# A change to a kernel

A Trainium2 kernel in raw Bass for eight cores. Each change is traced through the code before it is run; then its result is given, and at the end why.

## The inputs

From the reference program:

~~~python
kernel_name = 'mk_seq_postln_d2_jaxref_r8_812db2'
~~~

The reference program's inputs, by name, type and shape, before any split over the cores:

~~~text
L0_attn_x: float32 [4, 512, 512]
L0_attn_wq: float32 [512, 4096]
L0_attn_wk: float32 [512, 1024]
L0_attn_wv: float32 [512, 1024]
L0_attn_wo: float32 [4096, 512]
L0_ffn_w12: float32 [1024, 512]
L0_ffn_b12: float32 [1024]
L0_ffn_w3: float32 [512, 512]
L0_ffn_b3: float32 [512]
L1_attn_w_attn: float32 [512, 1536]
L1_attn_b_attn: float32 [1536]
L1_attn_w_proj: float32 [512, 512]
L1_attn_b_proj: float32 [512]
L1_ffn_w12: float32 [1024, 512]
L1_ffn_b12: float32 [1024]
L1_ffn_w3: float32 [512, 512]
L1_ffn_b3: float32 [512]
~~~

## The kernel

This version passes the check below. Parts that the changes do not touch are left out, as marked.

~~~python
import numpy as np
import concourse.bass as bass
from concourse import mybir
from contextlib import ExitStack
P = 128
CORES = 8
BATCH, SEQ, HID = 4, 512, 512
SHARE = CORES // BATCH
TT = SEQ // P
HC = HID // P
GROUPS, QH, HD = 8, 4, 128
L0_SCALE = float(HD) ** -0.5
# ... lines 13 to 27 left out
for _g in range(2, GROUPS):
# ... lines 29 to 33 left out
SLOPES = ((2.0 ** (-2.0 ** (-(np.log2(H1) - 3)))) ** np.arange(1, H1 + 1, dtype=np.float32)).astype(np.float32)
# ... lines 35 to 37 left out
def build(nc, x, xT, weights, b12, b12_rows, battn, bias_rows, rope, mask0, rel, ident, headscale, out):
# ... lines 39 to 41 left out
    with ctx:
        def sb(name, shape, dt=f32):
            return ctx.enter_context(nc.sbuf_tensor(name, shape, dt))
        def sem(name):
            return ctx.enter_context(nc.semaphore(name))
# ... lines 47 to 60 left out
        work = sb("work", [P, 5, 512])
# ... lines 62 to 83 left out
        cos_t, sin_t = tables[:, 0:SEQ], tables[:, SEQ:2 * SEQ]
        mask_t = tables[:, 2 * SEQ:3 * SEQ].rearrange("p (a k) -> p a k", a=2)
        bv_row, q_raw = tables[:, 0:HID], tables[:, HID:HID + OWN]
        work_all = work[:, :, :].rearrange("p a k -> p (a k)")
# ... lines 88 to 99 left out
        bank = [ctx.enter_context(nc.psum_tensor(f"bank{i}", [P, 512], f32)) for i in range(8)]
        A, S, T, O = bank[0:2], bank[2:4], bank[4:6], bank[6:8]
        SC, PJ = bank[0:3], bank[3]
        s_ident = sem("identity_loaded")
        s_rope = sem("rotary_and_mask_loaded")
        s_const = sem("constants_loaded")
        s_rel = sem("distances_loaded")
        s_hb = sem("halved_bias_ready")
        s_x = sem("x_loaded")
        s_xraw = [sem(f"x_transposed_loaded{c}") for c in range(HC)]
        s_x0_h = sem("x_transposed_high_done")
        s_x0 = sem("x_transposed_ready")
        s_stage = [sem(f"stage_full{i}") for i in range(2)]
        s_high = sem("weights_high_done")
        s_high0 = sem("first_weights_high_done")
        s_split = [sem(f"weights_split{i}") for i in range(2)]
        s_bias = sem("bias_row_loaded")
        s_bv = sem("value_bias_row_loaded")
        s_biased = sem("residual_biased")
        s_store = sem("out_stored")
        s_ln = sem("layernorm_done")
        s_tr = sem("xT_bank_full")
# ... lines 122 to 136 stand in the diff
        s_q = sem("q_ready")
        s_vT = sem("vT_copied")
        s_v_h = sem("v_high_done")
        s_v = sem("v_ready")
        s_masked = sem("scores_masked")
        s_exp = sem("exp_done")
        s_recip = sem("reciprocals_ready")
        s_p = sem("probs_ready")
        s_pT_h = sem("pT_high_done")
        s_pT = sem("pT_ready")
        s_aT_h = sem("aT_high_done")
        s_aT = sem("aT_ready")
        s_wo_last = sem("last_out_bank_full")
        s_whole = sem("last_out_added")
        s_up = sem("ffn_up_bank_full")
        s_tanh = sem("ffn_tanh_done")
        s_g = sem("gated_done")
        s_g_h = sem("gated_high_done")
        s_gT = sem("gated_ready")
        s_down = sem("ffn_down_bank_full")
        s_added = sem("ffn_down_added")
# ... lines 158 to 194 left out
        LAST = GROUPS - 1
# ... lines 196 to 205 left out
        def after(eng, s, count):
            if count > 0:
                eng.wait_ge(s, count)
# ... lines 209 to 240 left out
        def _(sp):
            def load_half(name, i):
                m = LOAD_NO[name]
                cols = LOADS[m][2] // 2
                after(sp, s_split[i], m)
# ... lines 246 to 249 left out
            def load_bias(k, used):
                after(sp, s_biased, used)
                sp.dma_start(bias_t[:, :], bias_rows[k]).then_inc(s_bias, 16)
            def stack(c):
                def move(dst, src, r):
                    for i, part in enumerate(src):
                        to, rows = slice(PR * i, PR * (i + 1)), slice(PR * r, PR * (r + 1))
                        sp.dma_start(word(dst[to, r]), word(part[rows, :, :])).then_inc(s1_stack[c % 2][r], 16)
                k_h1, k_l1 = k1[c % 2]
                sp.wait_ge(s1_k, c + 1)
                after(sp, s1_s, CU * (c - 1))
                keys = k_stack[c % 2].rearrange("p r (a k) -> p r a k", a=2)
                ahead = 1 if c < 2 else PAIRS
                for r in range(ahead):
                    move(keys, (k_h1, k_l1, k_h1), r)
                sp.wait_ge(s1_q, 2 * c + 2)
                for r in range(PAIRS):
                    move(q_stack[c % 2], (q1_h, q1_h, q1_l), r)
                    if r + ahead < PAIRS:
                        move(keys, (k_h1, k_l1, k_h1), r + ahead)
# ... lines 270 to 278 left out
            for dst, src in ((cos_t, rope[0]), (sin_t, rope[1]), (mask_t, mask0)):
                sp.dma_start(dst, src).then_inc(s_rope, 16)
# ... lines 281 to 284 left out
            for dst, src in ((headscale_t[:, :, :], headscale), (battn_t[:, :], battn), (b12_t[:, :], b12)):
                sp.dma_start(dst, src).then_inc(s_const, 16)
# ... lines 287 to 290 left out
            sp.wait_ge(s_masked, 16 * GROUPS)
# ... lines 292 to 295 left out
            stack(0)
            load("proj1")
            load_bias(2, 6)
            stack(1)
            load("up1b")
            stack(2)
            load("down1")
            stack(3)
# ... lines 304 to 310 left out
        def _(pool):
            def split(name):
                m = LOAD_NO[name]
                for i in range(2):
                    key, part, src = split_parts(name, i)
                    pool.wait_ge(s_stage[i], 16 * m + 16)
                    pool.sem_inc(s_seen["pool"], 1)
                    nc.gpsimd.tensor_copy(w_h[key][:, part], src).then_inc(s_high, 1)
                    pool.wait_ge(s_high, 2 * (m - EARLY) + i + 1)
                    nc.gpsimd.tensor_tensor(w_l[key][:, part], src, word(w_h[key][:, part]), ALU.subtract) \
                        .then_inc(s_split[i], 1)
            def add_bias(k, transposed, tiles):
                pool.wait_ge(s_bias, 16 * k + 16)
                pool.wait_ge(s_tr, transposed)
                for t in tiles:
                    nc.gpsimd.tensor_tensor(xn[:, t, :], xn[:, t, :], bias_t[:, :], ALU.add).then_inc(s_biased, 1)
            def add_own_bias(i):
# ... lines 328 to 330 left out
                nc.gpsimd.tensor_tensor(xn[:, t, :], xn[:, t, :], bias_t[:, :], ALU.add).then_inc(s_biased, 1)
            for name, _, _ in LOADS[EARLY:LOAD_NO["query1"]]:
                if name[0] in "kqo" and name[-1] in "234567" and len(name) <= 3:
                    g = int(name[-1]) - 2
                    if name[0] == "k":
                        pool.wait_ge(s_a[0], 3 * g + 2)
                    elif name[0] == "q":
                        pool.wait_ge(s_a[1], 3 * g + 3)
                    else:
                        pool.wait_ge(s_o[1], 4 * g + 4)
                elif name in ("up0a", "up0b"):
                    pool.wait_ge(s_a[1], 3 * (LAST - (name == "up0a")) + 3)
                elif name == "down0":
                    pool.wait_ge(s_o[1], 4 * (LAST - 1) + 4)
                elif name == "key1":
                    pool.wait_ge(s_a[0], 3 * LAST + 2)
# ... lines 347 to 364 left out
            for i, t in enumerate(OWN_TILES):
                pool.wait_ge(s2_tr, 2 * i + 2)
                nc.gpsimd.tensor_tensor(xn[:, t, :], xn[:, t, :], bias_t[:, :], ALU.add).then_inc(s_biased, 1)
        def three(out_ap, ah, al, bh, bl, first=True, last=True, skip=False):
            nc.tensor.matmul(out_ap, ah, bh, start=first, stop=False, skip_group_check=skip)
            nc.tensor.matmul(out_ap, ah, bl, start=False, stop=False, skip_group_check=skip)
            return nc.tensor.matmul(out_ap, al, bh, start=False, stop=last, skip_group_check=skip)
        def project(out_ap, name, width, col, moving, each=None, chunks=range(HC)):
            key, off = slot_of(name)
            for c in chunks:
                if each:
                    each(c)
                a = off + c * width + col
                last = three(out_ap, w_h[key][:, a:a + P], w_l[key][:, a:a + P],
                             moving(xT_h, c), moving(xT_l, c), c == 0, c == HC - 1)
            return last
        def all_tokens(part, c):
            return part[:, c, :]
        def own_tokens(part, c):
            return part[:, c, :].rearrange("p (y a s) -> p y a s", y=2, a=4)[:, :, 0:4:3, :]
        def down(out_ap, name, lo, chunks=range(4)):
            key, _ = slot_of(name)
            for c in chunks:
                last = three(out_ap, aT_h[:, c, lo:lo + P], aT_l[:, c, lo:lo + P],
# ... lines 389 to 397 stand in the diff
            def weights_ready(name):
                for i in range(2):
                    pe.wait_ge(s_split[i], LOAD_NO[name] + 1)
            def transpose_x(ev):
                ln, tiles, _ = TRANSPOSES[ev]
                after(pe, s_xT, 2 * ev)
                for i, t in enumerate(tiles):
                    pe.wait_ge(s_ln, LN_DONE[ln] + i + 1)
                    for c in range(HC):
                        at = (c % 2) * 256 + i * P
                        last = nc.tensor.transpose(T[c // 2][:, at:at + P], xn[:, t, c * P:(c + 1) * P], ident_t[:, :])
                        if i == 1 and c % 2:
                            last.then_inc(s_tr, 1)
            def xT_chunk(ev):
                def each(c):
                    if c % 2 == 0:
                        pe.wait_ge(s_xT, 2 * ev + c // 2 + 1)
                return each
            def project_early(out_ap, name, width, moving, ev):
                w, _ = slot_of(name)
                for c in range(HC):
                    if c % 2 == 0:
                        pe.wait_ge(s_tr_h, 2 * ev + c // 2 + 1)
                    a = slice(c * width, c * width + P)
                    nc.tensor.matmul(out_ap, w_h[w][:, a], moving(xT_h, c), start=c == 0, stop=False)
                    nc.tensor.matmul(out_ap, w_l[w][:, a], moving(xT_h, c), start=False, stop=False)
                for c in range(HC):
                    xT_chunk(ev)(c)
                    nc.tensor.matmul(out_ap, w_h[w][:, c * width:c * width + P], moving(xT_l, c), start=False,
                                     stop=c == HC - 1)
            def l0_step(n):
                front, back = n < GROUPS, n > 0
                n1, p, pb = n - 1, n % 2, (n - 1) % 2
                def x_chunk(c):
                    pe.wait_ge(s_x0, c + 1)
                    pe.wait_ge(s_split[c // 2], 1)
                def q_chunk(c):
                    pe.wait_ge(s_split[c // 2], 2)
# ... lines 436 to 452 stand in the diff
                    pe.wait_ge(s_q, 4 * n + h + 1)
                    if h == 0:
                        pe.wait_ge(s_k, n + 1)
                    for i in range(TT):
                        if i % 2 == 0:
                            after(pe, s_s_free[i // 2], 4 * n + h)
                        lo = P if i == 0 else 0
                        k0 = (i - 1) * P + lo
                        last = three(S[i // 2][:, (i % 2) * 256 + lo:(i % 2) * 256 + 256],
                                     q_h[:, h % 2, i * P:(i + 1) * P], q_l[:, h % 2, i * P:(i + 1) * P],
                                     k_h[:, p, k0:(i + 1) * P], k_l[:, p, k0:(i + 1) * P])
                        if i % 2 == 1:
                            last.then_inc(s_s[i // 2], 1)
                def transposes(n, h):
                    if n == 0 and h == 0:
                        pe.wait_ge(s_ident, 16)
                    pe.wait_ge(s_p, 4 * n + h + 1)
                    for b in range(2):
                        after(pe, s_t_free[b], (5 * n + h + (h > 0)) if b == 0 else (4 * n + h))
                        for k, (i, j) in enumerate(T_BLOCKS[b]):
# ... lines 473 to 476 left out
                def v_transposes():
                    pe.wait_ge(s_vT, n + 1)
                    after(pe, s_t_free[0], 5 * n + 1)
                    for t in range(TT):
                        last = nc.tensor.transpose(T[0][:, t * P:(t + 1) * P], work[:, 4, t * P:(t + 1) * P],
                                                   ident_t[:, :])
                    last.then_inc(s_t[0], 1)
                def pv(n, h):
# ... lines 485 to 488 left out
                    after(pe, s_o_free[b], 4 * n + h // 2)
# ... lines 490 to 493 left out
                                     pT_h[:, h % 2, seg], pT_l[:, h % 2, seg], j == 0, j == 3, skip=True)
                    last.then_inc(s_o[b], 1)
                def wo_tile(t):
                    b = t % 2
                    if t == 0:
                        weights_ready(f"o{n1}")
                        pe.wait_ge(s_aT, 4 * n1 + 3)
                    after(pe, s_o_free[b], 4 * n1 + 2 + t // 2)
                    if t == 0:
                        down(O[b][:, :], f"o{n1}", 0, range(3))
                        pe.wait_ge(s_aT, 4 * n1 + 4)
                        down(O[b][:, :], f"o{n1}", 0, (3,)).then_inc(s_o[b], 1)
                    else:
                        down(O[b][:, :], f"o{n1}", t * P).then_inc(s_o[b], 1)
                def wo_last(t, chunks):
                    for c in chunks:
                        if t == 0:
                            pe.wait_ge(s_aT, 4 * n1 + c + 1)
                        last = down(bank[t][:, :], f"o{n1}", t * P, (c,))
                    if chunks[-1] == HC - 1:
                        last.then_inc(s_wo_last, 1)
# ... lines 515 to 529 stand in the diff
                    q(n, 0)
                if back:
                    transposes(n1, 3)
                    if not front:
                        wo_chunk(0)
# ... lines 535 to 547 stand in the diff
                    wo_chunk(2)
                    wo_chunk(3)
                    for t in HALF_TILES[1]:
                        wo_last(t, range(QH))
                elif back:
                    wo_tile(0)
                if front:
                    scores(1)
                    if not back:
                        q(n, 3)
                    transposes(n, 0)
                    if not back:
                        k(1)
                if back and front:
                    wo_tile(1)
                if front:
                    if back:
                        q(n, 3)
                    v_transposes()
                    scores(2)
                    if not back:
                        q(1, 0)
                if back and front:
                    wo_tile(2)
                if front:
                    transposes(n, 1)
                if back and n < LAST:
                    wo_tile(3)
                if front:
# ... lines 577 to 579 left out
                if front:
                    pv(n, 0)
                    if not back:
                        v(1)
                    transposes(n, 2)
            def ffn_up(f, ms):
# ... lines 586 to 588 left out
                for m in ms:
# ... lines 590 to 592 left out
                    after(pe, s_g, 4 * (f - 1) + m + 1)
# ... lines 594 to 598 left out
            def ffn_down(f, chunks):
# ... lines 600 to 602 left out
                after(pe, s_added, f)
# ... lines 604 to 627 left out
            def l1_keys(c, chunks):
                if chunks[0] == 0:
                    pe.wait_ge(s1_qraw, c)
                    after(pe, s1_aT, c - 2)
# ... lines 632 to 645 left out
            def l1_scores(u):
# ... lines 647 to 652 left out
                after(pe, s1_masked, u - 2)
# ... lines 654 to 658 left out
            def l1_transposes(u):
                pe.wait_ge(s1_exp, u + 1)
                after(pe, s1_pT[u % 2], u // 2)
# ... lines 662 to 667 left out
            def l1_pv(u):
# ... lines 669 to 672 left out
                if g == 0 or u == group_end(g - 1):
                    after(pe, s1_nat, g - 1)
# ... lines 675 to 722 left out
            def own_up(i, half, parts=(0, 1)):
# ... lines 724 to 728 left out
                after(pe, s2_add, (half + 1) * i)
# ... lines 730 to 759 left out
            for n in range(GROUPS + 1):
# ... lines 761 to 814 left out
            own_up(0, 1, (1,))
            own_up(1, 0)
            own_gated_transposes(0, 0)
            own_gated_transposes(0, 1)
            own_up(1, 1)
            own_down(0, range(2))
            own_gated_transposes(1, 0)
            own_down(0, range(2, HC))
            own_gated_transposes(1, 1)
            own_down(1, range(HC))
        @block.scalar
        def _(act):
            def copy(dst, src):
                return nc.scalar.activation(dst, src, ACT.Copy)
            def transpose_x(ev):
                lo = TRANSPOSES[ev][2]
                for b in range(2):
                    act.wait_ge(s_tr, 2 * ev + b + 1)
                    copy(xT_h[:, 2 * b:2 * b + 2, lo:lo + 256], T[b][:, :].rearrange("p (c s) -> p c s", c=2)) \
                        .then_inc(s_tr_h, 1)
# ... lines 835 to 858 stand in the diff
                        act.wait_ge(s_masked, 16 * n + 4 * h + i + 1)
                        col = (h % 2) * 4 + i
                        nc.scalar.activation(probs[:, h % 2, i, lo:256], probs[:, h % 2, i, lo:256], ACT.Exp,
                                             bias=negmax[:, col:col + 1], scale=-1.0,
                                             accum_out=sums[:, col:col + 1]).then_inc(s_exp, 1)
                def scale_probs(h):
                    act.wait_ge(s_recip, 4 * n + h + 1)
                    c0 = (h % 2) * 4
                    for i in range(TT):
                        pr = probs[:, h % 2, i, P if i == 0 else 0:256]
                        last = nc.scalar.activation(pr, pr, ACT.Copy, scale=recips[:, c0 + i:c0 + i + 1])
                    last.then_inc(s_p, 1)
                def pT_high(n, h):
                    for b in range(2):
                        act.wait_ge(s_t[b], (5 * n + 1 + h + (h > 0)) if b == 0 else (4 * n + h + 1))
                        w = len(T_BLOCKS[b]) * P
                        copy(pT_h[:, h % 2, b * 512:b * 512 + w], T[b][:, 0:w]).then_inc(s_pT_h, 1)
                def v_high():
                    act.wait_ge(s_t[0], 5 * n + 2)
                    copy(v_hl[:, p, 0, :, :], T[0][:, :].rearrange("p (t d) -> p t d", d=P)).then_inc(s_v_h, 1)
                def aT_high(n, h):
# ... lines 880 to 892 stand in the diff
                if back:
# ... lines 894 to 923 stand in the diff
                act.wait_ge(s_up, 4 * f + m + 1)
                after(act, s_g, 4 * f + m - 1)
                nc.scalar.activation(work[:, m % 2, 0:256], bank[m][:, 0:256], ACT.Tanh, scale=0.5,
                                     bias=hb12_t[:, m:m + 1]).then_inc(s_tanh, 1)
            def gated_high(f, m):
                lo = FFNS[f][1]
                act.wait_ge(s_g, 4 * f + m + 1)
                copy(aT_h[:, m, lo:lo + 256], work[:, 2 + m % 2, 0:256]).then_inc(s_g_h, 1)
            def gather_own(i):
                act.wait_ge(s_tr, 2 * (2 + i) + 2)
                t = OWN_TILES[i]
                copy(xn[64:P, t, :], xn[64:P, t + 1, :]).then_inc(s1_own, 1)
            def l1_k_high(c):
                for r in range(PAIRS):
                    after(act, s1_stack[c % 2][r], 96 * (c // 2))
                act.wait_ge(s1_kproj, c + 1)
                nc.scalar.activation(k1[c % 2][0], K_BANK[c][:, :].rearrange("p (a k) -> p a k", a=2), ACT.Identity,
                                     bias=battn_t[:, CH + c:CH + c + 1]).then_inc(s1_kh, 1)
            def l1_q_raw(c):
                act.wait_ge(s1_qproj, c + 1)
                after(act, s1_q, 2 * c)
                nc.scalar.activation(q_raw, Q_BANK1[c][:, 0:OWN], ACT.Identity,
                                     bias=battn_t[:, c:c + 1]).then_inc(s1_qraw, 1)
            def l1_q_high(c):
                for r in range(PAIRS):
                    after(act, s1_stack[(c - 1) % 2][r], 96 * ((c + 1) // 2))
# ... lines 950 to 961 left out
            def l1_pT(u):
                act.wait_ge(s1_t, u + 1)
                after(act, s1_pv, u - 2)
                copy(pT1[:, u % 3, :], T[0][:, :]).then_inc(s1_pT[0], 1)
            def l1_aT_high(c):
                act.wait_ge(s1_natT, c + 1)
                copy(aT_h[:, c, 0:OWN], PJ[:, OWN:2 * OWN]).then_inc(s1_aT_h, 1)
            def l1_last_aT_high(i):
                act.wait_ge(s1_natT, CH + i)
                copy(aT_h[:, CH - 1, i * P:(i + 1) * P], LAST_OUT_BANK[i][:, 0:P]).then_inc(s1_aT_h, 1)
            def own_xT_high(i):
                for b in range(2):
                    act.wait_ge(s2_tr, 2 * i + b + 1)
                    copy(xT_h[:, 2 * b:2 * b + 2, i * P:(i + 1) * P],
# ... lines 976 to 980 left out
            def own_gated_high(i, half):
                act.wait_ge(s2_gtr, 2 * i + half + 1)
                copy(aT_h[:, 2 * half:2 * half + 2, i * P:(i + 1) * P],
                     GT_BANK[i][half][:, 0:256].rearrange("p (c s) -> p c s", c=2)).then_inc(s2_g_h, 1)
            def first_weights_high(name, i):
                key, part, src = split_parts(name, i)
                act.wait_ge(s_stage[i], 16 * LOAD_NO[name] + 16)
                copy(w_h[key][:, part], src).then_inc(s_high0, 1)
            def x_high(c):
                act.wait_ge(s_xraw[c], 16)
                copy(xT_h[:, c, :], x_raw[:, c, :]).then_inc(s_x0_h, 1)
# ... lines 992 to 997 left out
            for n in range(GROUPS + 1):
# ... lines 999 to 1047 left out
            own_gated_high(0, 1)
            own_tanh(1, 0)
            own_gated_high(1, 0)
            own_tanh(1, 1)
            own_gated_high(1, 1)
        @block.vector
        def _(dve):
            count = [0]
            def link(ins):
                count[0] += 1
                ins.then_inc(c_dve, 1)
                dve.wait_ge(c_dve, count[0])
            def low(dst, src, high):
                return nc.vector.tensor_tensor(dst, src, word(high), ALU.subtract)
            def transpose_x(ev):
                lo = TRANSPOSES[ev][2]
                for b in range(2):
                    dve.wait_ge(s_tr_h, 2 * ev + b + 1)
                    low(xT_l[:, 2 * b:2 * b + 2, lo:lo + 256], T[b][:, :].rearrange("p (c s) -> p c s", c=2),
                        xT_h[:, 2 * b:2 * b + 2, lo:lo + 256]).then_inc(s_xT, 1)
            def l0_step(n):
# ... lines 1069 to 1088 stand in the diff
                        q = (item - 1) % 2
                        low(q_l[:, q, :], rot, q_h[:, q, :]).then_inc(s_q, 1)
                def mask(h):
                    for i in range(TT):
                        lo = P if i == 0 else 0
                        col = (h % 2) * 4 + i
                        if i % 2 == 0:
                            dve.wait_ge(s_s[i // 2], 4 * n + h + 1)
                            dve.sem_inc(s_seen["dve"], 1)
                        nc.vector.tensor_tensor_reduce(
                            out=probs[:, h % 2, i, lo:256], in0=S[i // 2][:, (i % 2) * 256 + lo:(i % 2) * 256 + 256],
                            in1=mask_t[:, i % 2, lo:256], scale=-L0_SCALE, scalar=BIG, op0=ALU.add, op1=ALU.min,
                            accum_out=negmax[:, col:col + 1]).then_inc(s_masked, 1)
                        if i % 2 == 1:
                            dve.wait_ge(s_masked, 16 * n + 4 * h + i + 1)
                            dve.sem_inc(s_s_free[i // 2], 1)
                def invert_sums(h):
                    c0 = (h % 2) * 4
                    dve.wait_ge(s_exp, 16 * n + 4 * h + 4)
                    nc.vector.reciprocal(recips[:, c0:c0 + 4], sums[:, c0:c0 + 4]).then_inc(s_recip, 1)
                def pT_low(n, h):
# ... lines 1110 to 1115 left out
                    dve.sem_inc(s_pT, 1)
                def v_low():
                    dve.wait_ge(s_v_h, n + 1)
                    low(v_hl[:, p, 1, :, :], T[0][:, :].rearrange("p (t d) -> p t d", d=P),
                        v_hl[:, p, 0, :, :]).then_inc(s_v, 1)
                    dve.wait_ge(s_v, n + 1)
                    dve.sem_inc(s_t_free[0], 1)
                def aT_low(n, h):
                    dve.wait_ge(s_aT_h, 4 * n + h + 1)
                    low(aT_l[:, h, :], O[h % 2][:, :], aT_h[:, h, :]).then_inc(s_aT, 1)
                    dve.wait_ge(s_aT, 4 * n + h + 1)
                    dve.sem_inc(s_o_free[h % 2], 1)
                def accumulate(t):
                    if n1 == 0 and t == 0:
                        dve.wait_ge(s_x, 16)
                    if n1 == LAST:
                        dve.wait_ge(s_wo_last, t + 1)
                        nc.vector.tensor_tensor(xn[:, t, :], bank[t][:, :], xn[:, t, :], ALU.add).then_inc(s_whole, 1)
                        return
                    dve.wait_ge(s_o[t % 2], 4 * n1 + 3 + t // 2)
                    nc.vector.tensor_tensor(xn[:, t, :], O[t % 2][:, :], xn[:, t, :], ALU.add) \
# ... lines 1137 to 1145 stand in the diff
                    pT_low(n1, 3)
                if front:
                    rot_low(n, 1)
                if back:
# ... lines 1150 to 1160 stand in the diff
                    rot_low(n, 3)
                    pT_low(n, 0)
                if back:
                    accumulate(0)
                if front:
                    invert_sums(1)
                if back:
                    accumulate(1)
                if front:
                    rotate(n, 4)
                    v_low()
                    rot_low(n, 4)
                    mask(2)
                    invert_sums(2)
                else:
                    dve.wait_ge(s_whole, 2)
                    layernorm(0)
                if back:
                    accumulate(2)
                if front:
                    pT_low(n, 1)
                if back and n != LAST:
                    accumulate(3)
                if front:
                    mask(3)
# ... lines 1186 to 1189 left out
                if front:
                    invert_sums(3)
                    if n == 0:
                        rot_low(1, 0)
                    aT_low(n, 0)
                    pT_low(n, 2)
            def ln_tile_stats(k, t):
                link(nc.vector.bn_stats(stats[:, k, :], xn[:, t, :]))
                link(nc.vector.bn_aggr(meanvar[:, k, :], stats[:, k, :]))
# ... lines 1199 to 1203 left out
            def ln_rsqrt(ln, steps):
                cols = slice(ln_slot(ln, 0), ln_slot(ln, 0) + len(LN_TILES[ln]))
                var, y, z = (newton[:, k, cols] for k in range(3))
                for step in steps:
                    if step == 0:
                        link(nc.vector.tensor_scalar(var, meanvar[:, cols, 1], EPS, None, ALU.add))
                        link(nc.vector.tensor_scalar(y.bitcast(i32), var.bitcast(i32), 1, None, ALU.logical_shift_right))
                        link(nc.vector.tensor_scalar(y.bitcast(i32), y.bitcast(i32), -1.0, RSQRT_MAGIC, ALU.mult, ALU.add))
                    else:
                        link(nc.vector.tensor_tensor(z, y, y, ALU.mult))
                        link(nc.vector.scalar_tensor_tensor(z, z, -0.5, var, ALU.mult, ALU.mult))
                        link(nc.vector.scalar_tensor_tensor(y, z, 1.5, y, ALU.add, ALU.mult))
            def ln_apply(ln):
                for i, t in enumerate(LN_TILES[ln]):
                    k = ln_slot(ln, i)
                    nc.vector.tensor_scalar(xn[:, t, :], xn[:, t, :], meanvar[:, k, 0:1], newton[:, 1, k:k + 1],
                                            ALU.subtract, ALU.mult).then_inc(s_ln, 1)
# ... lines 1221 to 1224 left out
            def ffn_gate(f, m):
                e, g = work[:, m % 2, 0:256], work[:, 2 + m % 2, 0:256]
                dve.wait_ge(s_tanh, 4 * f + m + 1)
                link(nc.vector.tensor_scalar(e, e, 0.5, 0.5, ALU.mult, ALU.add))
                link(nc.vector.scalar_tensor_tensor(g, bank[m][:, 0:256], b12_t[:, m:m + 1], e, ALU.add, ALU.mult))
                nc.vector.scalar_tensor_tensor(g, bank[m][:, 256:512], b12_t[:, 4 + m:5 + m], g,
                                               ALU.add, ALU.mult).then_inc(s_g, 1)
            def gated_low(f, m):
                lo = FFNS[f][1]
                dve.wait_ge(s_g_h, 4 * f + m + 1)
                low(aT_l[:, m, lo:lo + 256], work[:, 2 + m % 2, 0:256], aT_h[:, m, lo:lo + 256]).then_inc(s_gT, 1)
            def ffn_residual(f):
                _, _, tiles = FFNS[f]
                dve.wait_ge(s_biased, 2 * f + 2)
                for i, t in enumerate(tiles):
                    dve.wait_ge(s_down, 2 * f + i + 1)
                    last = nc.vector.tensor_tensor(xn[:, t, :], O[i][:, :], xn[:, t, :], ALU.add)
                last.then_inc(s_added, 1)
                dve.wait_ge(s_added, f + 1)
            def l1_values(t):
# ... lines 1245 to 1247 left out
                nc.vector.tensor_tensor(v1[:, t, 0:HID], bank[V_BANK[t]][:, :], bv_row, ALU.add).then_inc(s1_v, 1)
            def l1_k_low(c):
                dve.wait_ge(s1_kh, c + 1)
                nc.vector.scalar_tensor_tensor(k1[c % 2][1], K_BANK[c][:, :].rearrange("p (a k) -> p a k", a=2),
                                               battn_t[:, CH + c:CH + c + 1], word(k1[c % 2][0]),
                                               ALU.add, ALU.subtract).then_inc(s1_k, 1)
            def l1_q_low(c):
                for e in range(2):
                    dve.wait_ge(s1_qh, 2 * c + e + 1)
                    nc.vector.scalar_tensor_tensor(q1_l[:, e, :], q_raw, headscale_t[:, c, e:e + 1],
                                                   word(q1_h[:, e, :]), ALU.mult, ALU.subtract).then_inc(s1_q, 1)
            def l1_mask(u):
                after(dve, s1_t, u - RING + 1)
                dve.wait_ge(s1_s, u + 1)
                dve.sem_inc(s_seen["dve"], 1)
                for H, which, cols in heads_of(u):
                    nm = (u % RING) * 2 + H % 2
                    last = nc.vector.tensor_tensor_reduce(
                        out=probs1[:, u % RING, cols], in0=SC[u % 3][:, cols],
                        in1=rel_t[:, XK:ROW] if which else rel_t[:, 0:XK],
                        scale=-slope(H), scalar=BIG, op0=ALU.add, op1=ALU.min, accum_out=negmax[:, nm:nm + 1])
                last.then_inc(s1_masked, 1)
            def l1_pT(u):
                dve.wait_ge(s1_t, u + 1)
                after(dve, s1_pv, u - 2)
                nc.vector.tensor_copy(pT1[:, u % 3, :], T[1][:, :]).then_inc(s1_pT[1], 1)
            def l1_normalise(g):
# ... lines 1275 to 1281 left out
                link(nc.vector.reciprocal(recips1[:, which, heads], sums1[:, which, heads]))
                dve.wait_ge(s1_pv, group_end(g))
                nc.vector.tensor_tensor(
                    nat[:, which, heads.start * D1:heads.stop * D1].rearrange("p w (h d) -> p w h d", d=D1),
                    O[g % 2][:, :].rearrange("p (w h d) -> p w h d", w=w, h=per)[:, :, :, 0:D1],
                    recips1[:, which, heads].unsqueeze(3).to_broadcast([P, w, per, D1]), ALU.mult).then_inc(s1_nat, 1)
# ... lines 1288 to 1294 left out
            def l1_residual(i):
# ... lines 1296 to 1298 left out
                link(nc.vector.tensor_tensor(xn[:, t, :], PROJ_BANK[i][:, :], xn[:, t, :], ALU.add))
# ... lines 1300 to 1306 left out
            def own_add(i, half):
# ... lines 1308 to 1310 left out
                nc.vector.tensor_tensor(gates[:, i, half, :], UP_BANK[half][:, :], brows[:, half, :], ALU.add) \
                    .then_inc(s2_add, 1)
            def own_gate(i, half):
                th, x1, x2 = tanhs[:, i, half, :], gates[:, i, half, 0:256], gates[:, i, half, 256:512]
                dve.wait_ge(s2_tanh, 2 * i + half + 1)
                link(nc.vector.scalar_tensor_tensor(th, th, 1.0, x1, ALU.add, ALU.mult))
                nc.vector.scalar_tensor_tensor(x1, th, 0.5, x2, ALU.mult, ALU.mult).then_inc(s2_g, 1)
            def own_gated_low(i, half):
                dve.wait_ge(s2_g_h, 2 * i + half + 1)
                dst = (slice(None), slice(2 * half, 2 * half + 2), slice(i * P, (i + 1) * P))
                low(aT_l[dst], GT_BANK[i][half][:, 0:256].rearrange("p (c s) -> p c s", c=2), aT_h[dst]).then_inc(s2_gT, 1)
            def own_residual(i):
# ... lines 1323 to 1325 left out
                link(nc.vector.tensor_tensor(xn[:, t, :], DOWN_BANK[i][:, :], xn[:, t, :], ALU.add))
                ln_tile_stats(i, t)
            def first_weights_low(name, i):
                key, part, src = split_parts(name, i)
                dve.wait_ge(s_high0, 2 * LOAD_NO[name] + i + 1)
                low(w_l[key][:, part], src, w_h[key][:, part]).then_inc(s_split[i], 1)
# ... lines 1332 to 1342 left out
            for n in range(GROUPS + 1):
                l0_step(n)
                if n == 0:
                    dve.wait_ge(s_const, 16 * N_CONST)
                    nc.vector.tensor_scalar(hb12_t[:, :], b12_t[:, :], 0.5, None, ALU.mult).then_inc(s_hb, 1)
# ... lines 1348 to 1428 left out
            ln_apply(6)
def token_order(share):
    own, other = np.arange(64) + 64 * share, np.arange(64) + 64 * (1 - share)
    local = [np.concatenate([own, other]), np.concatenate([other, own])]
    return local, np.concatenate([t * P + local[t % 2] for t in range(TT)])
def own_positions(order):
    return [np.concatenate([order[t * P:t * P + 64], order[(t + 1) * P + 64:(t + 2) * P]]) for t in (0, 2)]
def position_tables(share):
    local, order = token_order(share)
    half = HD // 2
    inv = (np.float32(10000.0) ** (-np.arange(half, dtype=np.float32) / np.float32(half))).astype(np.float32)
    ang = (inv[:, None] * order.astype(np.float32)[None, :]).astype(np.float32)
    cos, sin = np.cos(ang).astype(np.float32), np.sin(ang).astype(np.float32)
    masks = []
    for parity in range(2):
        q = local[parity][:, None]
        before = np.where(local[1 - parity][None, :] > q, 0.0, -BIG)
        same = np.where(local[parity][None, :] <= q, 0.0, -BIG)
        masks.append(np.concatenate([before, same], 1))
    rel = []
# ... lines 1449 to 1455 stand in the diff
    from concourse.bass_utils import run_bass_kernel_spmd as run
    g = {k: np.asarray(v) for k, v in inputs.items()}
    def slab(w):
        return np.ascontiguousarray(w.reshape(4, P, -1).transpose(1, 0, 2).reshape(P, -1))
    def rows(b):
        return np.ascontiguousarray(np.broadcast_to(b, (P, HID)))
    weights = {}
    gq = QH * HD
    for k in range(GROUPS):
        weights[f"q{k}"] = slab(g["L0_attn_wq"][:, k * gq:(k + 1) * gq])
        weights[f"kv{k}"] = slab(np.concatenate([g[n][:, k * HD:(k + 1) * HD] for n in ("L0_attn_wk", "L0_attn_wv")], 1))
        weights[f"o{k}"] = slab(g["L0_attn_wo"][k * gq:(k + 1) * gq])
    for n in range(LAYERS):
        w12 = g[f"L{n}_ffn_w12"].T
        for s in range(2):
            weights[f"up{n}{'ab'[s]}"] = slab(np.concatenate([w12[:, s * 256:(s + 1) * 256],
                                                              w12[:, 512 + s * 256:768 + s * 256]], 1))
        weights[f"down{n}"] = slab(g[f"L{n}_ffn_w3"].T)
    for k, name in enumerate(("query1", "key1", "value1")):
        weights[name] = slab(g["L1_attn_w_attn"][:, k * HID:(k + 1) * HID])
# ... lines 1476 to 1478 left out
    shared["b12"] = np.ascontiguousarray(g["L0_ffn_b12"].reshape(8, P).T)
    shared["b12_rows"] = np.ascontiguousarray(np.broadcast_to(
        g["L1_ffn_b12"].reshape(2, 2, 256).transpose(1, 0, 2).reshape(2 * HID), (P, 2 * HID)))
    shared["battn"] = np.ascontiguousarray(battn[:2 * HID].reshape(8, P).T)
    shared["bias_rows"] = np.stack([rows(b) for b in (g["L0_ffn_b3"], g["L1_attn_b_proj"], g["L1_ffn_b3"],
                                                      battn[2 * HID:])])
    shared["ident"] = np.eye(P, dtype=np.float32)
    row_head = np.arange(P) // D1
    shared["headscale"] = np.stack([np.stack([np.where(row_head % 2 == e, 1.0 / (D1 * SLOPES[c * HPC + row_head]), 0.0)
                                              for e in range(2)], 1) for c in range(CH)], 1).astype(np.float32)
    maps = []
    for core in range(CORES):
# ... lines 1491 to 1493 left out
        maps.append({**shared, **position_tables(share),
                     "x": np.ascontiguousarray(xb.reshape(TT, P, HID).transpose(1, 0, 2)),
                     "xT": np.ascontiguousarray(xb.T.reshape(HC, P, SEQ).transpose(1, 0, 2))})
# ... lines 1497 to 1502 left out
    whole = np.empty((BATCH, SEQ, HID), np.float32)
    for core in range(CORES):
# ... lines 1505 to 1508 left out
~~~

## The check

Each version is built for the chip and then run in the instruction-level simulator with its race detector on. The run must end, and the outputs must be finite and agree with the reference within bounds. A version can fail by a data race, a semaphore race, a deadlock, NaN or inf, wrong values, a read of memory that it has not written, or a refusal by the build. The simulator fills memory that was never written with NaN and refuses most reads of bytes that still belong to an earlier tile.

## Change 1, to the kernel above

~~~diff
--- before.py
+++ after.py
@@ -122,15 +122,12 @@
         s_tr_h = sem("xT_high_done")
         s_xT = sem("xT_ready")
         s_a = [sem(f"proj_bank_full{i}") for i in range(2)]
-        s_a_free = [sem(f"proj_bank_free{i}") for i in range(2)]
         s_s = [sem(f"score_bank_full{i}") for i in range(2)]
         s_s_free = [sem(f"score_bank_free{i}") for i in range(2)]
         s_t = [sem(f"transpose_bank_full{i}") for i in range(2)]
         s_t_free = [sem(f"transpose_bank_free{i}") for i in range(2)]
         s_o = [sem(f"out_bank_full{i}") for i in range(2)]
         s_o_free = [sem(f"out_bank_free{i}") for i in range(2)]
-        s_swap = [sem(f"swapped{i}") for i in range(2)]
-        s_swap_free = [sem(f"swapped_free{i}") for i in range(2)]
         s_rot = sem("rotated")
         s_rot_h = sem("rotated_high_done")
         s_k = sem("k_ready")
@@ -389,9 +386,11 @@
                              w_h[key][:, c * 512:(c + 1) * 512], w_l[key][:, c * 512:(c + 1) * 512],
                              c == 0, c == 3)
             return last
-        Q_BANK = ((1, 0), (1, 1), (0, 2), (1, 2))
+        Q_BANK = ((1, 0), (0, 2), (1, 1), (1, 2))
         def k_bank(n):
             return O[1] if n == 1 else A[0]
+        def rope_bank(n, item):
+            return k_bank(n) if item == 0 else A[Q_BANK[item - 1][0]]
         T_BLOCKS = [[(0, 0), (1, 0), (1, 1), (2, 1)], [(2, 2), (3, 2), (3, 3)]]
         @block.tensor
         def _(pe):
@@ -436,17 +435,23 @@
                 def k(n):
                     if n > 0:
                         weights_ready(f"kv{n}")
-                    if n != 1:
-                        after(pe, s_a_free[0], 3 * n)
+                    if n > 1:
+                        pe.wait_ge(s_q, 4 * n - 2)
                     project(k_bank(n)[:, :], f"kv{n}", 256, 0, all_tokens, x_chunk if n == 0 else None).then_inc(s_a[0], 1)
                 def v(n):
-                    after(pe, s_a_free[0], 3 * n + (n != 1))
+                    if n == 1:
+                        pe.wait_ge(s_q, 2)
+                    else:
+                        pe.wait_ge(s_k, n + 1)
                     project(A[0][:, :], f"kv{n}", 256, P, all_tokens).then_inc(s_a[0], 1)
                 def q(n, h):
                     if h == 0 and n > 0:
                         weights_ready(f"q{n}")
                     b, use = Q_BANK[h]
-                    after(pe, s_a_free[b], 3 * n + use)
+                    if h == 1:
+                        pe.wait_ge(s_vT, n + 1)
+                    else:
+                        after(pe, s_q, 4 * n + (0, 0, 1, 3)[h])
                     project(A[b][:, :], f"q{n}", 512, h * P, all_tokens, q_chunk if n == h == 0 else None) \
                         .then_inc(s_a[b], 1)
                 def scores(h):
@@ -515,15 +520,15 @@
                 def wo_chunk(c):
                     if c == 0:
                         weights_ready(f"o{n1}")
+                        pe.wait_ge(s_q, 4 * GROUPS)
                         for b in range(2):
-                            pe.wait_ge(s_a_free[b], 3 * GROUPS)
                             pe.wait_ge(s_s_free[b], 4 * GROUPS)
                     for t in HALF_TILES[0]:
                         wo_last(t, (c,))
                 if front and n != 1:
                     k(n)
                 if n == 1:
-                    pe.wait_ge(s_a_free[0], 3 + 1)
+                    pe.wait_ge(s_k, 2)
                 if back:
                     pv(n1, 1)
                 if front and n != 1:
@@ -535,13 +540,12 @@
                     pv(n1, 2)
                 if front and n != 1:
                     v(n)
-                if front:
-                    q(n, 1)
                 if back:
                     if not front:
                         wo_chunk(1)
                     pv(n1, 3)
                 if front:
+                    q(n, 1)
                     scores(0)
                     q(n, 2)
                 if back and not front:
@@ -835,24 +839,13 @@
             def l0_step(n):
                 front, back = n < GROUPS, n > 0
                 n1, p = n - 1, n % 2
-                def swap(n, item):
-                    b, use = (0, 0) if item == 0 else Q_BANK[item - 1]
-                    sbuf = item % 2
-                    sidx = (3 * n + item // 2) if sbuf == 0 else (2 * n + item // 2)
-                    src = k_bank(n) if item == 0 else A[b]
-                    act.wait_ge(s_a[b], 3 * n + use + 1)
-                    after(act, s_swap_free[sbuf], sidx)
-                    copy(work[0:64, sbuf, :], src[64:128, :])
-                    copy(work[64:128, sbuf, :], src[0:64, :]).then_inc(s_swap[sbuf], 1)
                 def high(n, item):
                     dst = k_h[:, n % 2, :] if item == 0 else q_h[:, (item - 1) % 2, :]
                     act.wait_ge(s_rot, 5 * n + item + 1)
-                    copy(dst, work[:, 2 + item % 2, :]).then_inc(s_rot_h, 1)
+                    copy(dst, rope_bank(n, item)[:, :]).then_inc(s_rot_h, 1)
                 def v_copy():
                     act.wait_ge(s_a[0], 3 * n + 2)
                     copy(work[:, 4, :], A[0][:, :]).then_inc(s_vT, 1)
-                    act.wait_ge(s_vT, n + 1)
-                    act.sem_inc(s_a_free[0], 1)
                 def exps(h):
                     for i in range(TT):
                         lo = P if i == 0 else 0
@@ -880,13 +873,9 @@
                     act.wait_ge(s_o[h % 2], 4 * n + h // 2 + 1)
                     copy(aT_h[:, h, :], O[h % 2][:, :]).then_inc(s_aT_h, 1)
                 if front and n != 1:
-                    swap(n, 0)
                     high(n, 0)
                 if back:
                     aT_high(n1, 1)
-                if front:
-                    swap(n, 1)
-                if back:
                     pT_high(n1, 3)
                 if front:
                     high(n, 1)
@@ -894,30 +883,25 @@
                     aT_high(n1, 2)
                 if front:
                     v_copy()
-                    swap(n, 2)
+                    high(n, 2)
                 if back:
                     aT_high(n1, 3)
                 if front:
-                    high(n, 2)
                     exps(0)
-                    swap(n, 3)
                     scale_probs(0)
                     high(n, 3)
                     pT_high(n, 0)
                     exps(1)
                     scale_probs(1)
-                    swap(n, 4)
                     v_high()
                     high(n, 4)
                     exps(2)
-                    if n == 0:
-                        swap(1, 0)
                     scale_probs(2)
                     pT_high(n, 1)
                     exps(3)
-                    scale_probs(3)
                     if n == 0:
                         high(1, 0)
+                    scale_probs(3)
                     aT_high(n, 0)
                     pT_high(n, 2)
             def ffn_tanh(f, m):
@@ -1069,20 +1053,16 @@
                 front, back = n < GROUPS, n > 0
                 n1, p = n - 1, n % 2
                 def rotate(n, item):
-                    b = 0 if item == 0 else Q_BANK[item - 1][0]
-                    sbuf = item % 2
-                    sidx = (3 * n + item // 2) if sbuf == 0 else (2 * n + item // 2)
-                    rot = work[:, 2 + item % 2, :]
-                    dve.wait_ge(s_swap[sbuf], sidx + 1)
-                    src = k_bank(n) if item == 0 else A[b]
-                    nc.vector.tensor_tensor(rot, src[:, :], cos_t, ALU.mult).then_inc(s_a_free[b], 1)
-                    link(nc.vector.tensor_tensor(work[:, sbuf, :], work[:, sbuf, :], sin_t, ALU.mult))
-                    nc.vector.tensor_tensor(rot, rot, work[:, sbuf, :], ALU.add).then_inc(s_rot, 1)
-                    dve.wait_ge(s_rot, 5 * n + item + 1)
-                    dve.sem_inc(s_swap_free[sbuf], 1)
+                    b, use = (0, 0) if item == 0 else Q_BANK[item - 1]
+                    src, cross = rope_bank(n, item), work[:, 0, :]
+                    dve.wait_ge(s_a[b], 3 * n + use + 1)
+                    nc.vector.tensor_tensor(cross[0:64, :], src[64:128, :], sin_t[64:128, :], ALU.mult)
+                    link(nc.vector.tensor_tensor(cross[64:128, :], src[0:64, :], sin_t[0:64, :], ALU.mult))
+                    link(nc.vector.tensor_tensor(src[:, :], src[:, :], cos_t, ALU.mult))
+                    nc.vector.tensor_tensor(src[:, :], src[:, :], cross, ALU.add).then_inc(s_rot, 1)
                 def rot_low(n, item):
                     dve.wait_ge(s_rot_h, 5 * n + item + 1)
-                    rot = work[:, 2 + item % 2, :]
+                    rot = rope_bank(n, item)[:, :]
                     if item == 0:
                         low(k_l[:, n % 2, :], rot, k_h[:, n % 2, :]).then_inc(s_k, 1)
                     else:
@@ -1137,9 +1117,10 @@
                         .then_inc(s_o_free[t % 2], 1)
                 if front and n != 1:
                     rotate(n, 0)
-                    rot_low(n, 0)
                 if back:
                     aT_low(n1, 1)
+                if front and n != 1:
+                    rot_low(n, 0)
                 if front:
                     rotate(n, 1)
                 if back:
@@ -1150,11 +1131,11 @@
                     aT_low(n1, 2)
                 if front:
                     rotate(n, 2)
+                    mask(0)
                 if back:
                     aT_low(n1, 3)
                 if front:
                     rot_low(n, 2)
-                    mask(0)
                     invert_sums(0)
                     rotate(n, 3)
                     mask(1)
@@ -1449,7 +1430,7 @@
     for q, keys in zip(own_positions(order), (XK, YK)):
         r = order[None, :keys] - q[:, None]
         rel.append(np.where(r <= 0, r, -BIG))
-    return {"rope": np.stack([np.concatenate([cos, cos]), np.concatenate([-sin, sin])]),
+    return {"rope": np.stack([np.concatenate([cos, cos]), np.concatenate([sin, -sin])]),
             "mask0": np.stack(masks, 1).astype(np.float32), "rel": np.concatenate(rel, 1).astype(np.float32)}
 def kernel(**inputs):
     import concourse.bacc as bacc
~~~

### Trace

1. Hunks in order.
 - Semaphores: `s_a_free`, `s_swap` and `s_swap_free` are removed.
 - `Q_BANK` becomes ((1,0),(0,2),(1,1),(1,2)), and `rope_bank` is new.
 - PE `k`, `v`, `q`: the waits move to `s_q`, `s_k` and `s_vT`.
 - `wo_chunk` waits on `s_q`. At n == 1 PE waits `s_k` 2. `q(n, 1)` moves behind `pv(n1, 3)`.
 - Act: `swap` is gone, `high` reads PSUM, `v_copy` no longer frees a bank, and the order is new.
 - DVE: `rotate` works in place in PSUM with `work[:, 0, :]` as cross term, `rot_low` reads PSUM, and `rot_low(n,0)` and `mask(0)` move.
 - Host: the sine table has its sign halves exchanged.

2. Arithmetic of the rotation. Before, rows 0:64 received src[64:128] times the table's rows 0:64, which held -sin. Now `cross[0:64, :]` is src[64:128] times `sin_t[64:128, :]`, and those rows hold -sin under the new `[sin, -sin]`. Rows 64:128 are src[0:64] times sin. The cosine product and the sum are unchanged, so the values match.

3. Operand legality. Each half product has one PSUM input and one SBUF input, both starting at 64 or both at 0. The output starts at the other multiple of 64, in SBUF. The add takes src from PSUM and cross from SBUF. `rot_low` takes rot from PSUM and the high part from SBUF. The Trainium skill's PSUM page allows at most one tensor input from PSUM and 4-byte writes by VectorE; the banks are f32. Neither limit is touched. No instruction here has two SBUF tensor inputs in different quadrants.

4. Ordering inside `rotate`. Could the first half product still be in flight when the cosine product overwrites src, or when the add reads cross[0:64]? It has no increment. The second half is linked (`c_dve` is waited), and VectorE's queue is strict FIFO, so its completion follows the first's. The cosine product is also linked before the add. The add raises `s_rot`, and `high` waits for 5n+item+1.

5. Is `cross` reused too early? The DVE order is rotate 0, low 0, rotate 1, low 1, rotate 2, low 2, rotate 3, low 3, rotate 4, low 4. Each low waits `s_rot_h`, which Act gives only after `s_rot`. The previous add has therefore finished reading `cross` before the next rotate. `rotate(1,0)` lies in left-out lines, but `invert_sums(3)` is followed directly by `rot_low(1,0)`, so it must come earlier than the invert.

6. Bank A[0], n=0. `k(0)` gives s_a[0]=1. Rotate, high and low give s_k=1. `v(0)` waits s_k 1 and gives s_a[0]=2. `v_copy` gives s_vT=1. `q(0,1)` waits s_vT 1 and gives s_a[0]=3. `rotate(0,2)` has b=0, use=2 and waits for 3. Its low is the second `s_q`. `v(1)` waits s_q 2 and writes A[0] only then. `k(1)` goes to O[1], giving s_a[0]=4, and v(1) gives 5. `rotate(1,0)` waits 4, and `v_copy` at n=1 waits 5. `q(1,1)` waits s_vT 2 and gives 6.

7. A[0] at n=2: `k(2)` waits s_q 6, which is the low of q(1,1). At n=7 it waits 26, and `v(7)` waits s_k 8. Every handover follows the last reader, so no two engines meet in the bank.

8. Bank A[1]: q0, q2, q3 give 3n+1, 3n+2, 3n+3. The waits are s_q 4n, 4n+1 and 4n+3. The last A[1] tenants before them are q3 of n-1, q0 and q2, whose lows are exactly those counts. `q(1,0)` in step 0 waits 4, given by `rot_low(0,4)`.

9. Bank O[1] with k(1): pv(0,1) would overwrite it. PE waits `s_k` 2 first, and that count comes from `rot_low(1,0)`, the final reader. Between the two, `pv(0,0)` goes to O[0] by the b of its head, and `aT_high(0,0)` reads `O[0]`.

10. Final step n=8: `wo_chunk(0)` waits s_q 32 and s_s_free 32 on both. s_q 32 is q(7,3)'s low, after q(7,1)'s. A[0] and A[1] are both idle.

11. Query operand slots, since the freeing changed. `high(n,3)` overwrites q_h slot 0, read by scores(0). It needs rotate(n,3), which needs q(n,2), issued behind scores(0), and MATMULs complete in program order. `high(n,4)` overwrites slot 1, read by scores(1), and q(n,3) stands behind scores(1) for n=0 and for later n. `high(n,1)` follows q(n,0), behind scores(2) of the previous group; in step 0, `q(1,0)` also stands behind scores(2). `high(n,2)` follows q(n,1), behind the previous scores(3). k_h alternates by n%2.

12. Deadlock, middle trip n=3.
 - PE: k waits s_q 10, past. pv(2,1), q(3,0), transposes(2,3) and pv(2,2) follow, then v waits s_k 4.
 - DVE: rotate 0, then aT_low(2,1), which needs pv(2,1) and Act's aT_high(2,1). Act does high 0, then aT_high(2,1). Then rot_low 0 gives s_k 4. Nothing here needs v.
 - Act: pT_high(2,3) needs the transposes already issued. high 1 needs rotate 1, which needs q(3,0). aT_high(2,2) needs pv(2,2). v_copy then has v.
 - PE: pv(2,3) needs pT_low(2,3) and aT_low(2,1), both reachable. q(3,1) has s_vT 4. scores(0) has s_q 13, then q(3,2).
 - wo_tile(0) needs s_aT 12. DVE reaches aT_low(2,3) through rotate 2 (q(3,1) issued) and mask(0) (scores(0) issued). Act reaches aT_high(2,3) through high 2. All precede wo_tile(0) on PE, so it proceeds.
 - scores(1) needs rot_low 2, next on DVE. q(3,3) needs s_q 15, from rot_low 3 behind mask(1), and scores(1) is already issued.

13. Deadlock, step 0. q(0,3) waits s_q 3, from low 3. That needs mask(1) from scores(1), issued ahead, and Act's high 3 behind scale_probs(0), fed by invert_sums(0). v_transposes comes after transposes(0,0), and v_high precedes high 4. q(1,0) needs low 4, which asks nothing of later PE work. At the tail, Act's `high(1,0)` now stands before scale_probs(3). It needs rotate(1,0), which by step 5 precedes invert_sums(3), so there is no cycle. v(1) needs s_q 2, past.

14. `mask(0)` earlier: it overwrites probs slot 0, read by transposes(n1,2). It waits s_s from scores(0), behind those transposes on PE.

15. Pool's weight waits: s_a[0] ≥ 3g+2 is still v(g). s_a[1] ≥ 3g+3 is still q3(g), and q(g,1) was issued earlier on PE, so its weights are read. `work[:, 4, :]` is rewritten by v_copy after v(n), behind v_transposes(n-1); v(1) likewise stands behind v_transposes(0).

16. Tables: the bias row overwrites cos after `s_masked` 128, which follows rotate(7,4) on DVE. Whether a left-out line still names a removed semaphore cannot be seen; all printed uses are gone.

17. Weighing: no fault was found. The riskiest access is the in-place PSUM rotation in A[0], shared by k, v and q1. `pe.wait_ge(s_k, n + 1)`, `pe.wait_ge(s_vT, n + 1)` and `pe.wait_ge(s_q, 4 * n - 2)` close it. The forecast is a pass.

Verdict before the run: it passes the check (chance of passing: 88 in 100).

### Result

The version passed the check. It also gave the right result on a Trainium2 chip.

## Why change 1 passed

A near version failed with a data race:

~~~text
PsumBankConflict: PSUM bank conflict (core 0): PE WRITE(bank1) and the earlier DVE READ(bank1) both use PSUM bank 1, partitions 0-31, and nothing orders them: the earlier instruction is DVE instruction #19 and engine PE is only synchronized with DVE instructions through #18.
Prior Instruction I-5555 : DVE TensorTensor wait:S[rotated_high_done]>=2 out=[dt.float32r@q_hl_set+1024:[[2048, 128], [1, 512]]] in=[dt.float32@bank1_set:[[512, 128], [1, 512]], dt.float32@q_hl_set:[[2048, 128], [1, 512]]] op=AluOpType.subtract  update:S[q_ready]++1
[cut]
~~~

From that version to this one:

~~~diff
--- before.py
+++ after.py
@@ -387,5 +387,5 @@
                              c == 0, c == 3)
             return last
-        Q_BANK = ((1, 0), (1, 1), (0, 2), (1, 2))
+        Q_BANK = ((1, 0), (0, 2), (1, 1), (1, 2))
         def k_bank(n):
             return O[1] if n == 1 else A[0]
@@ -541,6 +541,4 @@
                 if front and n != 1:
                     v(n)
-                if front:
-                    q(n, 1)
                 if back:
                     if not front:
@@ -548,4 +546,5 @@
                     pv(n1, 3)
                 if front:
+                    q(n, 1)
                     scores(0)
                     q(n, 2)
~~~

The easiest place to break is the bank of head 1. `q(n, 1)` waits only on `pe.wait_ge(s_vT, n + 1)`, which proves that ScalarE has copied the value projection out of A[0] but does not cover the low part of head 0 in A[1]. The line that keeps this right is `Q_BANK = ((1, 0), (0, 2), (1, 1), (1, 2))`: head 1 goes into A[0], whose last tenant was that value projection. Head 2 now follows head 0 in A[1], and waits for `s_q` 4n+1, the low part of head 0.

The near version had `(1, 1)` for head 1, so the same `s_vT` wait stood before a write to A[1], bank1. The message shows the prior instruction reading bank1: a VectorE subtract that waits on `rotated_high_done` >= 2 and raises `q_ready`. In group 0 that is the low part of head 0, which now reads its rotated value straight from PSUM. PE was synchronized only through DVE instruction #18, and this read is #19. The PE write is likely `q(0, 1)`; the printed part of the message does not name it.

The rule comes from the message and from the Trainium skill's PSUM page: two engines on one bank and quadrant must be ordered. The wait must therefore cover the last reader of the bank being written.

The trace in hindsight. The forecast was right. Steps 6 and 8 decided it: `s_vT` n+1 hands A[0] from v to head 1, and `s_q` 4n, 4n+1 and 4n+3 cover the three A[1] tenants. Recounted, k(2) waits 6, k(7) waits 26 and `wo_chunk` waits 32, as stated. Step 5's place for `rotate(1, 0)` and step 16's bias load into the tables rest on left-out lines. The result settles step 16's doubt about leftover uses of the removed semaphores, as far as the build and this run reach.

To carry over. When rotation is moved in place into PSUM and bank-free semaphores are replaced by waits on later results, list each bank's tenants in order and check that every new tenant's wait covers the last reader of that same bank, recounting whenever the head-to-bank table changes.
